# A change to a kernel

A Trainium2 kernel in Tile for eight cores. Each change is traced through the code before it is run; then its result is given, and at the end why.

## The inputs

From the reference program:

~~~python
kernel_name = 'mk_prb_d1_jaxref_r8_249ffe'
~~~

The reference program's inputs, by name, type and shape, before any split over the cores:

~~~text
L0_attn_u: bfloat16 [2, 2048, 128]
L0_attn_in_proj_w: bfloat16 [642, 128]
L0_attn_conv_w: bfloat16 [384, 1, 4]
L0_attn_conv_b: bfloat16 [384]
L0_attn_dt_bias: bfloat16 [2]
L0_attn_A_log: bfloat16 [2]
L0_attn_D_param: bfloat16 [2]
L0_attn_norm_w: bfloat16 [256]
L0_attn_out_proj_w: bfloat16 [128, 256]
L0_ffn_gate_w: bfloat16 [8, 128]
L0_ffn_w1: bfloat16 [8, 341, 128]
L0_ffn_w2: bfloat16 [8, 341, 128]
L0_ffn_w3: bfloat16 [8, 128, 341]
~~~

## The kernel

This version passes the check below.

~~~python
import contextlib
import numpy as np
import concourse.bass as bass
from concourse import mybir
BF = mybir.dt.bfloat16
F32 = mybir.dt.float32
ACT = mybir.ActivationFunctionType
ALU = mybir.AluOpType
ALL = ("core_a", "core_b", "hbm")
GROUPS = [list(range(8))]
M3 = (113, 113, 115)
CAP = 64
BUFS = {"m": 1, "h": 4, "acc0": 1, "acc1": 1, "acc2": 1}
def input_shard_spec():
    return {
        "L0_ffn_w1": (ALL, None, None),
        "L0_ffn_w2": (ALL, None, None),
        "L0_ffn_w3": (ALL, None, None),
    }
def core_table():
    t = np.zeros((8, 128, 8), np.float32)
    for r in range(8):
        j = r % 4
        t[r, :, 0] = 1.0 if j > 0 else 0.0
        t[r, :, 1] = 1.0 if j > 0 else 0.0
        t[r, :, 2] = 1.0 if j > 1 else 0.0
        t[r, :, 3] = 1.0 if j > 2 else 0.0
        t[r, :, 4] = 1.0 - t[r, :, 2]
        t[r, :, 5] = 1.0 - t[r, :, 3]
    return t
def kernel(tc, ins, outs):
    nc = tc.nc
    pe, dve, act, pool, sp = nc.tensor, nc.vector, nc.scalar, nc.gpsimd, nc.sync
    u = ins["L0_attn_u"].rearrange("b l d -> (b l) d")
    ins = {k: (v[tuple(slice(None) for _ in v.shape)]) for k, v in ins.items()}
    win = ins["L0_attn_in_proj_w"]
    pid = nc.partition_id()
    table = nc.inline_tensor(core_table(), name="core_table")
    AP = bass.AP
    with (
        tc.sbuf_pool(name="sb", bufs=1) as sb,
        tc.sbuf_pool(name="rot", bufs=3) as rot,
        tc.psum_pool(name="ps", bufs=1) as ps,
        contextlib.ExitStack() as stack,
    ):
        walls = [sb.tile([128, 8, 2 * m + 128], BF, name=f"wall{j}") for j, m in enumerate(M3)]
        sall = sb.tile([128, 8, 130], BF, name="sall")
        bigs = [sb.tile([128, 8, 256], BF, name=f"big{h}") for h in range(2)]
        cc = stack.enter_context(tc.collective(replica_groups=GROUPS, shared_outs=[t[:] for t in (*walls, sall, *bigs)], sems=6))
        ET = mybir.EngineType
        stack.enter_context(tc.manual_schedule(engines={ET.Activation, ET.Pool, ET.PE, ET.DVE, ET.SP}))
        incs = []
        def send(k, dst, src):
            incs.append(cc.remote_dma_broadcast_einops(dst[:], src, remote_sem=cc.sems[k], repeat="R p f -> S p R f"))
        def arrived(k, dst):
            cc.wait_inc(cc.sems[k], incs[k], acquire=[dst[:]])
        def bank(name, tag="m"):
            return ps.tile([128, 512], F32, name=name, tag=tag, bufs=BUFS[tag])
        def bankb(name, tag="m"):
            return ps.tile([128, 1024], BF, name=name, tag=tag, bufs=BUFS[tag])
        def bcast_row(ap1d, n):
            return ap1d.unsqueeze(0).broadcast_to([128, n])
        alog = sb.tile([128, 2], BF, name="alog")
        act.dma_start(out=alog[:], in_=bcast_row(ins["L0_attn_A_log"], 2))
        wx = sb.tile([128, 3, 128], BF, name="wx")
        act.dma_start(out=wx[:], in_=win[256:640, :].rearrange("(p j) c -> p j c", j=3))
        us = sb.tile([128, 5, 128], BF, name="us")
        pool.memset(us[:, 4, :], 0.0)
        dg = sb.tile([10, 128], BF, name="dg")
        pool.dma_start(out=dg[2:10, :], in_=ins["L0_ffn_gate_w"][:, :])
        pool.dma_start(out=dg[0:2, :], in_=win[640:642, :])
        dtb = sb.tile([128, 2], BF, name="dtb")
        act.dma_start(out=dtb[:], in_=bcast_row(ins["L0_attn_dt_bias"], 2))
        onesb = sb.tile([128, 512], BF, name="onesb")
        dve.memset(onesb[:], 1.0)
        sp.dma_start(out=us[:, 0:4, :].rearrange("p (h j) c -> p h (j c)", h=2), in_=u[bass.ds(pid * 512, 512), :].rearrange("(h p j) c -> p h (j c)", h=2, j=2))
        sp.dma_start(out=us[0:3, 4, :], in_=u[bass.ds(((pid + 7) % 8) * 512 + 509, 3), :])
        wz = sb.tile([128, 2, 128], BF, name="wz")
        w1n = sb.tile([115, 3, 128], BF, name="w1n")
        w2n = sb.tile([115, 3, 128], BF, name="w2n")
        w3n = sb.tile([128, 341], BF, name="w3n")
        for dst, src in ((w1n, ins["L0_ffn_w1"]), (w2n, ins["L0_ffn_w2"])):
            win3 = AP(tensor=src.tensor, offset=src.offset, ap=[[128, 115], [113 * 128, 3], [1, 128]])
            sp.dma_start(out=dst[:], in_=win3)
        sp.dma_start(out=w3n[:], in_=ins["L0_ffn_w3"][0, :, :])
        tab = sb.tile([128, 8], F32, name="tab")
        sp.dma_start(out=tab[:], in_=table[bass.ds(pid, 1), :, :].rearrange("o p k -> p (o k)"))
        dpar = sb.tile([128, 2], BF, name="dpar")
        sp.dma_start(out=dpar[:], in_=bcast_row(ins["L0_attn_D_param"], 2))
        nw = sb.tile([128, 2], BF, name="nw")
        sp.dma_start(out=nw[:], in_=ins["L0_attn_norm_w"].rearrange("(h p) -> p h", p=128))
        cw = sb.tile([128, 384, 4], BF, name="cw")
        sp.dma_start(out=cw[:].rearrange("p o k -> p (o k)"), in_=ins["L0_attn_conv_w"].rearrange("o a k -> (o a k)").unsqueeze(0).broadcast_to([128, 1536]))
        wo = sb.tile([128, 256], BF, name="wo")
        sp.dma_start(out=wo[:], in_=ins["L0_attn_out_proj_w"][:, :])
        cbr = sb.tile([128, 384], BF, name="cbr")
        dve.memset(cbr[:], 0.0)
        sp.dma_start(out=cbr[0:1, :], in_=ins["L0_attn_conv_b"].unsqueeze(0))
        sp.dma_start(out=wz[:], in_=win[0:256, :].rearrange("(p j) c -> p j c", j=2))
        cbc = sb.tile([128, 1], BF, name="cbc")
        for h in range(2):
            sp.dma_start(out=cbc[h * 64:(h + 1) * 64, :], in_=ins["L0_attn_conv_b"][320:384].unsqueeze(1))
        onesf = sb.tile([128, 128], F32, name="onesf")
        dve.memset(onesf[:], 1.0)
        epst = sb.tile([128, 1], F32, name="epst")
        dve.memset(epst[:], 1e-5)
        identb = sb.tile([128, 128], BF, name="identb")
        pool.affine_select(out=identb[:], in_=onesb[:, 0:128], pattern=[[1, 128]], compare_op=ALU.is_equal, fill=0.0, base=0, channel_multiplier=-1)
        identf = sb.tile([128, 128], F32, name="identf")
        pool.affine_select(out=identf[:], in_=onesf[:], pattern=[[1, 128]], compare_op=ALU.is_equal, fill=0.0, base=0, channel_multiplier=-1)
        upf = sb.tile([128, 128], F32, name="upf")
        pool.affine_select(out=upf[:], in_=onesf[:], pattern=[[1, 128]], compare_op=ALU.is_ge, fill=0.0, base=0, channel_multiplier=-1)
        wss = [sb.tile([128, 2 * m + 128], BF, name=f"ws{j}") for j, m in enumerate(M3)]
        for j, m in enumerate(M3):
            pool.memset(wss[j][96:128, 2 * m:2 * m + 128], 0.0)
        upb = sb.tile([128, 128], BF, name="upb")
        pool.affine_select(out=upb[:], in_=onesb[:, 0:128], pattern=[[1, 128]], compare_op=ALU.is_ge, fill=0.0, base=0, channel_multiplier=-1)
        iob = sb.tile([128, 128, 8], BF, name="iob")
        pool.iota(iob[:], pattern=[[1, 128], [0, 8]], base=1, channel_multiplier=0, allow_small_or_imprecise_dtypes=True)
        iota = sb.tile([128, 8], F32, name="iota")
        pool.iota(iota[:], pattern=[[1, 8]], base=0, channel_multiplier=0, allow_small_or_imprecise_dtypes=True)
        DI = sb.tile([128, 2, 128], BF, name="DI")
        for h in range(2):
            pool.tensor_tensor(out=DI[:, h, :], in0=identb[:], in1=dpar[:, h:h + 1].broadcast_to([128, 128]), op=ALU.mult)
        nw16 = sb.tile([128, 2], F32, name="nw16")
        pool.tensor_scalar(out=nw16[:], in0=nw[:], scalar1=16.0, scalar2=None, op0=ALU.mult)
        def warmup(n, tag="acc0"):
            warm = bank("warm", tag)
            for _ in range(n):
                pe.matmul(warm[:], lhsT=onesb[:, 0:128], rhs=onesb[:], start=True, stop=True)
        warmup(7)
        aneg = sb.tile([128, 2], F32, name="aneg")
        act.activation(out=aneg[:], in_=alog[:], func=ACT.Exp)
        wxT = sb.tile([128, 384], BF, name="wxT")
        wT = sb.tile([128, 4, 384], BF, name="wT")
        pwx = bankb("pwx", "h")
        for j in range(3):
            pe.transpose(pwx[:, j * 128:(j + 1) * 128], wx[:, j, :], identb[:])
        ptd = bankb("ptd", "acc1")
        dgT = sb.tile([128, 10], BF, name="dgT")
        ptu = bankb("ptu")
        for i in range(4):
            pe.transpose(ptu[:, i * 128:(i + 1) * 128], us[:, i, :], identb[:])
        uT = sb.tile([128, 512], BF, name="uT")
        unused = sb.tile([128, 1], F32, name="unused")
        act.activation(out=unused[:], in_=epst[:], func=ACT.Sqrt)
        dve.tensor_scalar(out=aneg[:], in0=aneg[:], scalar1=-1.0, scalar2=None, op0=ALU.mult)
        st6 = sb.tile([128, 5, 6], F32, name="st6")
        mv = sb.tile([128, 5, 2], F32, name="mv")
        for i in range(5):
            dve.bn_stats(st6[:, i, :], us[:, i, :])
        for i in range(5):
            dve.bn_aggr(mv[:, i, :], st6[:, i, :])
        rstd = sb.tile([128, 5], F32, name="rstd")
        pe.transpose(ptd[:, 0:10], dg[:, :], identb[0:10, 0:10])
        act.copy(wxT[:].rearrange("c (p j) -> c j p", j=3), pwx[:, 0:384].rearrange("c (j p) -> c j p", j=3))
        act.copy(uT[:], ptu[:, 0:512])
        act.copy(dgT[:], ptd[:, 0:10])
        act.activation(out=rstd[:], in_=mv[:, :, 1], func=ACT.Sqrt, bias=epst[:])
        act.activation(out=unused[:], in_=epst[:], func=ACT.Softplus)
        def expert_T(j):
            m = M3[j]
            pt = ps.tile([128, 384], BF, name=f"ptf{j}", tag=("m", "h", "acc0")[j], bufs=BUFS[("m", "h", "acc0")[j]])
            pe.transpose(pt[:, 0:m], w1n[0:m, j, :], identb[0:m, 0:m])
            pe.transpose(pt[:, 128:128 + m], w2n[0:m, j, :], identb[0:m, 0:m])
            pe.transpose(pt[0:m, 256:384], w3n[:, j * 113:j * 113 + m], identb[:])
            src = pt[:, 0:256].rearrange("p (a b) -> p a b", a=2)[:, :, 0:m]
            act.copy(wss[j][:, 0:2 * m].rearrange("p (a b) -> p a b", a=2), src)
            act.copy(wss[j][0:m, 2 * m:2 * m + 128], pt[0:m, 256:384])
        dve.reciprocal(out=rstd[:], in_=rstd[:])
        pg = bank("pg", "acc1")
        pgv = pg[:, 0:40].rearrange("p (i e) -> p i e", i=4)
        for i in range(4):
            pe.matmul(pgv[:, i, :], lhsT=uT[:, i * 128:(i + 1) * 128], rhs=dgT[:], start=True, stop=True)
        pe.matmul(pg[:, 40:50], lhsT=onesb[:, 0:128], rhs=dgT[:], start=True, stop=True)
        lg = sb.tile([128, 4, 10], F32, name="lg")
        dve.tensor_tensor(out=lg[:], in0=pg[:, 40:50].unsqueeze(1).broadcast_to([128, 4, 10]), in1=mv[:, 0:4, 0].unsqueeze(2).broadcast_to([128, 4, 10]), op=ALU.mult)
        dve.tensor_tensor(out=lg[:], in0=pgv, in1=lg[:], op=ALU.subtract)
        dve.tensor_tensor(out=lg[:], in0=lg[:], in1=rstd[:, 0:4].unsqueeze(2).broadcast_to([128, 4, 10]), op=ALU.mult)
        dtl = sb.tile([128, 2, 4], F32, name="dtl")
        dve.tensor_tensor(out=dtl[:], in0=lg[:, :, 0:2].rearrange("p i h -> p h i"), in1=dtb[:].unsqueeze(2).broadcast_to([128, 2, 4]), op=ALU.add)
        dt = sb.tile([128, 2, 4], F32, name="dt")
        act.activation(out=dt[:], in_=dtl[:], func=ACT.Softplus)
        expert_T(0)
        expert_T(1)
        expert_T(2)
        act.activation(out=unused[:], in_=epst[:], func=ACT.Exp)
        dve.tensor_tensor(out=rstd[:, 4:5], in0=rstd[:, 4:5], in1=tab[:, 0:1], op=ALU.mult)
        xn = sb.tile([128, 5, 128], BF, name="xn")
        def normed(*chunks):
            for i in chunks:
                dve.tensor_scalar(out=xn[:, i, :], in0=us[:, i, :], scalar1=mv[:, i, 0:1], scalar2=rstd[:, i:i + 1], op0=ALU.subtract, op1=ALU.mult)
        normed(4, 0, 1)
        dtA = sb.tile([128, 2, 4], F32, name="dtA")
        dve.tensor_tensor(out=dtA[:], in0=dt[:], in1=aneg[:].unsqueeze(2).broadcast_to([128, 2, 4]), op=ALU.mult)
        normed(2, 3)
        for k in range(4):
            pool.tensor_tensor(out=wT[:, k, :], in0=wxT[:], in1=cw[:, :, k], op=ALU.mult)
            if k:
                send(k - 1, walls[k - 1], wss[k - 1][:])
        DM = sb.tile([128, 2, 4, 128], BF, name="DM")
        for h in range(2):
            pool.tensor_tensor(out=DM[:, h], in0=upf[:].unsqueeze(1).broadcast_to([128, 4, 128]), in1=dt[:, h, :].unsqueeze(2).broadcast_to([128, 4, 128]), op=ALU.mult)
        cbf = sb.tile([128, 1], F32, name="cbf")
        pool.tensor_copy(cbf[:], cbc[:])
        c2w = sb.tile([128, 4, 2, 64], BF, name="c2w")
        for a in range(2):
            pool.tensor_copy(c2w[:, :, a, :], wT[:, :, 320:384])
        warmup(4, "acc2")
        pcum = bank("pcum", "acc1")
        pe.matmul(pcum[:, 0:8], lhsT=upf[:], rhs=dtA[:].rearrange("p h i -> p (h i)"), start=True, stop=True)
        cum = sb.tile([128, 2, 4], F32, name="cum")
        dve.tensor_copy(cum[:], pcum[:, 0:8].rearrange("p (h i) -> p h i", h=2))
        prs = [bank("pr"), bank("pr", "h")]
        def rows(h):
            for i in range(4):
                pe.matmul(prs[h][:, i * 128:(i + 1) * 128], lhsT=cum[:, h, i:i + 1].broadcast_to([128, 128]), rhs=identf[:], start=True, stop=True)
        rows(0)
        ptx = bankb("ptx", "acc2")
        pe.transpose(ptx[:, 512:516], xn[0:4, 4, :], identb[0:4, 0:4])
        for i in range(4):
            pe.transpose(ptx[:, i * 128:(i + 1) * 128], xn[:, i, :], identb[:])
        xT = sb.tile([128, 516], BF, name="xT")
        act.copy(xT[:, 1:4], ptx[:, 512:515])
        for h in range(2):
            act.copy(xT[:, 4 + h * 256:260 + h * 256].rearrange("c (p j) -> c j p", j=2), ptx[:, h * 256:(h + 1) * 256].rearrange("c (j p) -> c j p", j=2))
        rows(1)
        pxs = {}
        def conv_xb(i):
            px = pxs[i] = bank("px", "h" if i < 3 else "acc0")
            for k in range(4):
                pe.matmul(px[:, 0:320], lhsT=xT[:, i * 128 + k + 1:i * 128 + k + 129], rhs=wT[:, k, 0:320], start=(k == 0), stop=False)
            pe.matmul(px[:, 0:320], lhsT=onesb[:, 0:128], rhs=cbr[:, 0:320], start=False, stop=True)
        ptz = bankb("ptz", "acc0")
        for h in range(2):
            pe.transpose(ptz[:, 256 + h * 128:384 + h * 128], wo[:, h * 128:(h + 1) * 128], identb[:])
        for j in range(2):
            pe.transpose(ptz[:, j * 128:(j + 1) * 128], wz[:, j, :], identb[:])
        wzT = sb.tile([128, 256], BF, name="wzT")
        m8 = sb.tile([128, 4, 8], F32, name="m8")
        for i in range(4):
            dve.max(out=m8[:, i, :], in_=lg[:, i, 2:10])
        ed = sb.tile([128, 4], F32, name="ed")
        dve.tensor_tensor(out=ed[:], in0=m8[:, :, 1], in1=m8[:, :, 0], op=ALU.subtract)
        ix = sb.tile([128, 4, 8], mybir.dt.uint32, name="ix")
        for i in range(4):
            dve.max_index(out=ix[:, i, :], in_max=m8[:, i, :], in_values=lg[:, i, 2:10])
        ixf = sb.tile([128, 4, 2], F32, name="ixf")
        dve.tensor_copy(ixf[:], ix[:, :, 0:2])
        oh = sb.tile([128, 2, 4, 8], F32, name="oh")
        for k in range(2):
            dve.tensor_tensor(out=oh[:, k], in0=iota[:].unsqueeze(1).broadcast_to([128, 4, 8]), in1=ixf[:, :, k].unsqueeze(2).broadcast_to([128, 4, 8]), op=ALU.is_equal)
        mask = sb.tile([128, 32], BF, name="mask")
        dve.tensor_tensor(out=mask[:].rearrange("p (i e) -> p i e", i=4), in0=oh[:, 0], in1=oh[:, 1], op=ALU.add)
        pm = sb.tile([128, 4, 8], BF, name="pm")
        ovi = sb.tile([1, 1], mybir.dt.int32, name="ovi")
        def positions():
            pos = bank("pos", "acc1")
            pe.matmul(pos[:, 0:32], lhsT=upb[:], rhs=mask[:], start=True, stop=True)
            pe.matmul(pos[:, 32:64], lhsT=onesb[:, 0:128], rhs=mask[:], start=True, stop=True)
            dve.tensor_tensor(out=pm[:].rearrange("p i e -> p (i e)"), in0=pos[:, 0:32], in1=mask[:], op=ALU.mult)
            dve.tensor_reduce(out=ovi[:], in_=pos[0:1, 32:64], axis=mybir.AxisListType.X, op=ALU.max)
        P = [sb.tile([128, 2, CAP, 8], BF, name=f"P{h}") for h in range(2)]
        Pw = [sb.tile([128, 2, CAP, 8], BF, name=f"Pw{h}") for h in range(2)]
        PT = [sb.tile([128, 8, 128], BF, name=f"PT{h}") for h in range(2)]
        xg = [sb.tile([128, 2, 512], BF, name=f"xg{h}") for h in range(2)]
        def select(hf, base=0):
            for jj in range(2):
                dve.tensor_tensor(out=P[hf][:, jj], in0=iob[:, base:base + CAP, :], in1=pm[:, 2 * hf + jj, :].unsqueeze(1).broadcast_to([128, CAP, 8]), op=ALU.is_equal)
        def gather(hf, g, copy, tag="m"):
            px = bank("pgx", tag)
            pv = px[:].rearrange("c (e j s) -> c e j s", e=4, j=2)
            for jj in range(2):
                pe.matmul(pv[:, :, jj, :], lhsT=xn[:, 2 * hf + jj, :], rhs=P[hf][:, jj, :, 4 * g:4 * g + 4].rearrange("p s e -> p e s"), start=True, stop=True)
            copy(xg[hf][:, g, :], px[:])
        def weigh(hf, eng):
            for jj in range(2):
                eng.tensor_tensor(out=Pw[hf][:, jj], in0=P[hf][:, jj], in1=route[:, 2 * hf + jj, :].unsqueeze(1).broadcast_to([128, CAP, 8]), op=ALU.mult)
        def turn(hf, tag="h"):
            pt = bankb("ptp", tag)
            for e in range(8):
                pe.transpose(pt[:, e * 128:(e + 1) * 128], Pw[hf][:, :, :, e].rearrange("p j s -> p (j s)"), identb[:])
            act.copy(PT[hf][:].rearrange("p e t -> p (e t)"), pt[:])
        L = sb.tile([128, 2, 4, 128], BF, name="L")
        Ld = sb.tile([128, 2, 4, 128], BF, name="Ld")
        Ec = sb.tile([128, 4, 128], F32, name="Ec")
        for h in range(2):
            prv = prs[h][:].rearrange("p (i t) -> p i t", i=4)
            ag = rot.tile([128, 4, 128], F32, name="ag", tag="ag", bufs=2)
            dve.tensor_tensor(out=ag[:], in0=prv, in1=cum[:, h, :].unsqueeze(2).broadcast_to([128, 4, 128]), op=ALU.subtract)
            act.activation(out=Ec[h * 64:(h + 1) * 64], in_=prv[h * 64:(h + 1) * 64], func=ACT.Exp)
            act.activation(out=L[:, h], in_=ag[:], func=ACT.Exp)
        positions()
        select(0)
        act.copy(wzT[:].rearrange("c (p j) -> c j p", j=2), ptz[:, 0:256].rearrange("c (j p) -> c j p", j=2))
        woT = sb.tile([128, 2, 128], BF, name="woT")
        for h in range(2):
            act.activation(out=woT[:, h, :], in_=ptz[:, 256 + h * 128:384 + h * 128], func=ACT.Copy, scale=nw16[:, h:h + 1])
        act.activation(out=ed[:], in_=ed[:], func=ACT.Exp)
        for h in range(2):
            dve.tensor_scalar(out=L[:, h], in0=L[:, h], scalar1=1.0, scalar2=None, op0=ALU.min)
            pool.tensor_tensor(out=Ld[:, h], in0=L[:, h], in1=DM[:, h], op=ALU.mult)
        conv_xb(0)
        conv_xb(1)
        gather(0, 0, dve.tensor_copy)
        gather(0, 1, dve.tensor_copy, "h")
        tw = sb.tile([128, 2, 4], F32, name="tw")
        dve.tensor_scalar(out=tw[:, 1], in0=ed[:], scalar1=1.0, scalar2=None, op0=ALU.add)
        dve.reciprocal(out=tw[:, 0], in_=tw[:, 1])
        dve.tensor_tensor(out=tw[:, 1], in0=ed[:], in1=tw[:, 0], op=ALU.mult)
        for k in range(2):
            dve.tensor_tensor(out=oh[:, k], in0=oh[:, k], in1=tw[:, k].unsqueeze(2).broadcast_to([128, 4, 8]), op=ALU.mult)
        route = sb.tile([128, 4, 8], BF, name="route")
        dve.tensor_tensor(out=route[:], in0=oh[:, 0], in1=oh[:, 1], op=ALU.add)
        conv_xb(2)
        conv_xb(3)
        for j in range(3):
            arrived(j, walls[j])
        xB = sb.tile([128, 4, 320], BF, name="xB")
        for i in range(4):
            act.activation(out=xB[:, i, :], in_=pxs[i][:, 0:320], func=ACT.Silu)
        C2 = sb.tile([128, 512], BF, name="C2")
        def conv_c():
            pc = bank("pc", "acc2")
            for k in range(4):
                pe.matmul(pc[:], lhsT=c2w[:, k].rearrange("p a b -> p (a b)"), rhs=xT[:, k + 1:k + 513], start=(k == 0), stop=(k == 3))
            act.activation(out=C2[:], in_=pc[:], func=ACT.Silu, bias=cbf[:])
        sz = sb.tile([128, 2, 512], BF, name="sz")
        def gate_z(h, tag="m"):
            pz = bank("pz", tag)
            pe.matmul(pz[:], lhsT=wzT[:, h * 128:(h + 1) * 128], rhs=xT[:, 4:516], start=True, stop=True)
            act.activation(out=sz[:, h, :], in_=pz[:], func=ACT.Silu)
        units = [(hf, g, j) for hf in range(2) for g in range(2) for j in range(3)]
        youts = [ps.tile([128, 2, 128], F32, name=f"yout{jj}", tag=f"acc{jj + 1}", bufs=1) for jj in range(2)]
        live = {}
        ys = {}
        def first(n):
            hf, g, j = units[n]
            m, wv = M3[j], walls[j]
            p1 = bank("p1", "h")
            for e in range(4):
                pe.matmul(p1[0:m, e * 128:(e + 1) * 128], lhsT=wv[:, 4 * g + e, 0:m], rhs=xg[hf][:, g, e * 128:(e + 1) * 128], start=True, stop=True)
            s1 = rot.tile([128, 512], BF, name="s1", tag="s1", bufs=6)
            act.activation(out=s1[0:m, :], in_=p1[0:m, :], func=ACT.Silu)
            live[n] = s1
        def second(n):
            hf, g, j = units[n]
            m, wv = M3[j], walls[j]
            p2 = bank("p2", "h")
            for e in range(4):
                pe.matmul(p2[0:m, e * 128:(e + 1) * 128], lhsT=wv[:, 4 * g + e, m:2 * m], rhs=xg[hf][:, g, e * 128:(e + 1) * 128], start=True, stop=True)
            a = rot.tile([128, 512], BF, name="a", tag="a", bufs=4)
            dve.tensor_tensor(out=a[0:m, :], in0=live[n][0:m, :], in1=p2[0:m, :], op=ALU.mult)
            live[n] = a
        def third(n):
            hf, g, j = units[n]
            m, wv = M3[j], walls[j]
            if j == 0:
                ys[hf, g] = bank("y", "acc0")
            y, a = ys[hf, g], live.pop(n)
            for e in range(4):
                pe.matmul(y[:, e * 128:(e + 1) * 128], lhsT=a[0:m, e * 128:(e + 1) * 128], rhs=wv[0:m, 4 * g + e, 2 * m:2 * m + 128],
                          start=(j == 0 and e == 0), stop=(j == 2), skip_group_check=True)
        def keep(hf, g, copy):
            ysb = rot.tile([128, 512], BF, name="ysb", tag="ysb", bufs=4)
            copy(ysb[:], ys[hf, g][:])
            ys[hf, g] = ysb
        def combine(hf, g, opens=False):
            ysb = ys.pop((hf, g))
            for e in range(4):
                for jj in range(2):
                    r = slice(jj * 64, (jj + 1) * 64)
                    pe.matmul(youts[jj][:, hf, :], lhsT=PT[hf][r, 4 * g + e, :], rhs=ysb[r, e * 128:(e + 1) * 128],
                              start=(opens and e == 0), stop=True, skip_group_check=True)
        def spill(hf):
            select(hf, CAP)
            weigh(hf, pool)
            turn(hf)
            for g in range(2):
                gather(hf, g, act.copy)
                for j in range(3):
                    n = units.index((hf, g, j))
                    first(n)
                    second(n)
                    third(n)
                keep(hf, g, act.copy)
                combine(hf, g)
        o = outs[0].rearrange("b l d -> (b l) d").rearrange("(r h p j) c -> h p r (j c)", r=8, h=2, j=2)
        def finish_half(hf):
            res = sb.tile([128, 2, 128], BF, name=f"res{hf}")
            for jj in range(2):
                dve.tensor_tensor(out=res[:, jj, :], in0=t1[:, 2 * hf + jj], in1=youts[jj][:, hf, :], op=ALU.add)
            send(4 + hf, bigs[hf], res[:].rearrange("p j c -> p (j c)"))
        def store_half(hf):
            arrived(4 + hf, bigs[hf])
            for q in range(2):
                sp.dma_start(out=o[hf][:, 4 * q:4 * q + 4, :], in_=bigs[hf][:, 4 * q:4 * q + 4, :])
        BT = sb.tile([64, 512], BF, name="BT")
        Bw = sb.tile([128, 4, 2, 64], BF, name="Bw")
        Mt = sb.tile([128, 2, 4, 128], BF, name="Mt")
        R = sb.tile([128, 3, 128], F32, name="R")
        pay = sb.tile([128, 130], BF, name="pay")
        pp = sb.tile([128, 4], F32, name="pp")
        S4 = sb.tile([128, 512], F32, name="S4")
        G = sb.tile([128, 4, 128], BF, name="G")
        R16 = sb.tile([128, 3, 128], BF, name="R16")
        CP = sb.tile([128, 512], BF, name="CP")
        CE = sb.tile([128, 512], BF, name="CE")
        sel = sb.tile([128, 3, 130], BF, name="sel")
        cf = sb.tile([128, 4], F32, name="cf")
        sin = sb.tile([128, 128], F32, name="sin")
        sinb = sb.tile([128, 128], BF, name="sinb")
        yg = sb.tile([128, 2, 512], BF, name="yg")
        sq = sb.tile([128, 2, 512], BF, name="sq")
        rr = sb.tile([128, 4], F32, name="rr")
        rsx = sb.tile([128, 4], F32, name="rsx")
        rsg = sb.tile([128, 4], mybir.dt.int32, name="rsg")
        rst = sb.tile([128, 4], F32, name="rst")
        t1 = sb.tile([128, 4, 128], F32, name="t1")
        held = {}
        def bt():
            ptb = bankb("ptb", "h")
            for i in range(4):
                pe.transpose(ptb[0:64, i * 128:(i + 1) * 128], xB[:, i, 256:320], identb[:])
            act.copy(BT[:], ptb[0:64, 0:512])
        def weighted_b():
            for h in range(2):
                dve.tensor_tensor(out=Bw[:, :, h, :], in0=xB[:, :, 256:320], in1=Ld[:, h, :, 127].unsqueeze(2).broadcast_to([128, 4, 64]), op=ALU.mult)
        def decays():
            dve.memset(pp[:, 0:1], 1.0)
            dve.tensor_copy(pp[:, 1:2], Ec[:, 0, 127:128])
            for i in range(1, 3):
                dve.tensor_tensor(out=pp[:, i + 1:i + 2], in0=pp[:, i:i + 1], in1=Ec[:, i, 127:128], op=ALU.mult)
            dve.tensor_tensor(out=pay[:, 128:130].bitcast(F32), in0=pp[:, 3:4], in1=Ec[:, 3, 127:128], op=ALU.mult)
        def state_products():
            psS = bank("psS")
            for i in range(4):
                for h in range(2):
                    pe.matmul(psS[h * 64:(h + 1) * 64, i * 128:(i + 1) * 128], lhsT=Bw[:, i, h, :], rhs=xB[:, i, h * 128:(h + 1) * 128], start=True, stop=True)
            act.copy(S4[:], psS[:])
        def states():
            dve.tensor_copy(R[:, 0, :], S4[:, 0:128])
            for i in range(1, 4):
                dst = R[:, i, :] if i < 3 else pay[:, 0:128]
                dve.scalar_tensor_tensor(out=dst, in0=R[:, i - 1, :], scalar=Ec[:, i, 127:128], in1=S4[:, i * 128:(i + 1) * 128], op0=ALU.mult, op1=ALU.add)
            send(3, sall, pay[:])
        def scaled_c():
            pool.tensor_tensor(out=CE[:], in0=C2[:], in1=Ec[:].rearrange("p i t -> p (i t)"), op=ALU.mult)
        def carried_c():
            pool.tensor_copy(R16[:], R[:])
            pool.tensor_tensor(out=CP[:].rearrange("p (i t) -> p i t", i=4), in0=CE[:].rearrange("p (i t) -> p i t", i=4), in1=pp[:].unsqueeze(2).broadcast_to([128, 4, 128]), op=ALU.mult)
        def gram():
            pgm = bank("pgm", "h")
            for i in range(4):
                pe.matmul(pgm[:, i * 128:(i + 1) * 128], lhsT=BT[:, i * 128:(i + 1) * 128], rhs=C2[0:64, i * 128:(i + 1) * 128], start=True, stop=True)
            act.copy(G[:].rearrange("p i t -> p (i t)"), pgm[:])
        def mix(h):
            dve.tensor_tensor(out=Mt[:, h], in0=Ld[:, h], in1=G[:], op=ALU.mult)
            pool.tensor_tensor(out=Mt[:, h], in0=Mt[:, h], in1=DI[:, h, :].unsqueeze(1).broadcast_to([128, 4, 128]), op=ALU.add)
        def carry_in():
            dve.tensor_copy(sel[:], sall[:, bass.ds((pid // 4) * 4, 3), :])
            selD = sel[:, :, 128:130].bitcast(F32)
            pool.tensor_scalar(out=cf[:, 3:4], in0=selD[:, 1, :], scalar1=tab[:, 2:3], scalar2=tab[:, 4:5], op0=ALU.mult, op1=ALU.add)
            pool.tensor_scalar(out=cf[:, 2:3], in0=selD[:, 2, :], scalar1=tab[:, 3:4], scalar2=tab[:, 5:6], op0=ALU.mult, op1=ALU.add)
            pool.tensor_scalar(out=cf[:, 1:2], in0=cf[:, 2:3], scalar1=tab[:, 2:3], scalar2=None, op0=ALU.mult)
            pool.tensor_scalar(out=cf[:, 0:1], in0=cf[:, 2:3], scalar1=cf[:, 3:4], scalar2=tab[:, 1:2], op0=ALU.mult, op1=ALU.mult)
        def carry_mix():
            dve.tensor_scalar(out=sin[:], in0=sel[:, 0, 0:128], scalar1=cf[:, 0:1], scalar2=None, op0=ALU.mult)
            dve.scalar_tensor_tensor(out=sin[:], in0=sel[:, 1, 0:128], scalar=cf[:, 1:2], in1=sin[:], op0=ALU.mult, op1=ALU.add)
            dve.scalar_tensor_tensor(out=sinb[:], in0=sel[:, 2, 0:128], scalar=tab[:, 3:4], in1=sin[:], op0=ALU.mult, op1=ALU.add)
        def local_outputs(h):
            py = held[h] = bank("py", ("m", "h")[h])
            hs = slice(h * 64, (h + 1) * 64)
            for i in range(4):
                pe.matmul(py[:, i * 128:(i + 1) * 128], lhsT=xB[:, i, h * 128:(h + 1) * 128], rhs=Mt[:, h, i, :], start=(i == 0), stop=False, skip_group_check=True)
            for i in range(1, 4):
                pe.matmul(py[:, i * 128:(i + 1) * 128], lhsT=R16[hs, i - 1, :], rhs=CE[hs, i * 128:(i + 1) * 128], start=False, stop=False, skip_group_check=True)
        def carried_outputs(h):
            hs = slice(h * 64, (h + 1) * 64)
            pe.matmul(held[h][:], lhsT=sinb[hs, :], rhs=CP[hs, :], start=False, stop=True, skip_group_check=True)
            dve.tensor_tensor(out=yg[:, h, :], in0=held[h][:], in1=sz[:, h, :], op=ALU.mult)
            if h:
                act.activation(out=sq[:, h, :], in_=yg[:, h, :], func=ACT.Square)
            else:
                pool.tensor_tensor(out=sq[:, h, :], in0=yg[:, h, :], in1=yg[:, h, :], op=ALU.mult)
        def square_sums():
            pss = held["pss"] = bank("pss", "h")
            sqv = sq[:].rearrange("p h (q t j) -> p h q j t", q=2, j=2)
            for i in range(4):
                for h in range(2):
                    pe.matmul(pss[:, i:i + 1], lhsT=sqv[:, h, i // 2, i % 2, :], rhs=onesb[:, 0:1], start=(h == 0), stop=(h == 1))
            dve.tensor_scalar(out=rsx[:], in0=pss[:, 0:4], scalar1=256e-5, scalar2=None, op0=ALU.add)
            dve.tensor_scalar(out=rsg[:], in0=rsx[:].bitcast(mybir.dt.int32), scalar1=1, scalar2=None, op0=ALU.logical_shift_right)
            dve.tensor_scalar(out=rr[:].bitcast(mybir.dt.int32), in0=rsg[:], scalar1=-1.0, scalar2=float(0x5F3759DF), op0=ALU.mult, op1=ALU.add)
        def newton():
            for _ in range(2):
                pool.tensor_tensor(out=rst[:], in0=rr[:], in1=rr[:], op=ALU.mult)
                pool.tensor_tensor(out=rst[:], in0=rst[:], in1=rsx[:], op=ALU.mult)
                pool.tensor_scalar(out=rst[:], in0=rst[:], scalar1=-0.5, scalar2=1.5, op0=ALU.mult, op1=ALU.add)
                pool.tensor_tensor(out=rr[:], in0=rr[:], in1=rst[:], op=ALU.mult)
        def project():
            pm = held["pm"] = bank("pm")
            ygv = yg[:].rearrange("p h (q t j) -> p h q j t", q=2, j=2)
            for i in range(4):
                for h in range(2):
                    pe.matmul(pm[:, i * 128:(i + 1) * 128], lhsT=ygv[:, h, i // 2, i % 2, :], rhs=woT[:, h, :], start=(h == 0), stop=(h == 1))
        def residual():
            for i in range(4):
                dve.scalar_tensor_tensor(out=t1[:, i, :], in0=held["pm"][:, i * 128:(i + 1) * 128], scalar=rr[:, i:i + 1], in1=us[:, i, :], op0=ALU.mult, op1=ALU.add)
        weigh(0, pool)
        select(1)
        first(0)
        conv_c()
        bt()
        first(1)
        weighted_b()
        state_products()
        decays()
        scaled_c()
        second(0)
        first(2)
        gram()
        states()
        second(1)
        first(3)
        mix(0)
        carried_c()
        arrived(3, sall)
        plan = {
            0: [lambda: gather(1, 0, dve.tensor_copy, "h"), lambda: gate_z(0)],
            1: [carry_in, lambda: mix(1), lambda: gate_z(1, "h"), lambda: weigh(1, pool)],
            2: [lambda: gather(1, 1, dve.tensor_copy), lambda: keep(0, 0, act.copy)],
            3: [carry_mix, lambda: turn(0, "m")],
            4: [lambda: local_outputs(0), lambda: carried_outputs(0)],
            5: [lambda: combine(0, 0, True), lambda: keep(0, 1, act.copy), lambda: local_outputs(1), lambda: carried_outputs(1)],
            6: [lambda: turn(1)],
            7: [lambda: combine(0, 1), square_sums, project],
            8: [newton, lambda: keep(1, 0, act.copy)],
            10: [residual, lambda: combine(1, 0)],
            11: [lambda: keep(1, 1, act.copy), lambda: combine(1, 1)],
        }
        for n in range(12):
            if n + 4 < 12:
                first(n + 4)
            if n + 2 < 12:
                second(n + 2)
            third(n)
            for f in plan.get(n, ()):
                f()
            if n == 7:
                over = nc.values_load(ovi[0:1, 0:1], engines=(ET.Activation, ET.Pool, ET.PE, ET.DVE), min_val=0, max_val=128)
        with tc.If(over > CAP, preferred_fallthrough_block=False):
            spill(0)
            spill(1)
        for hf in range(2):
            finish_half(hf)
        for hf in range(2):
            store_half(hf)
~~~

## The check

Each version is built for the chip and then run in the instruction-level simulator with its race detector on. The run must end, and the outputs must be finite and agree with the reference within bounds. A version can fail by a data race, a semaphore race, a deadlock, NaN or inf, wrong values, a read of memory that it has not written, or a refusal by the build. The simulator fills memory that was never written with NaN and refuses most reads of bytes that still belong to an earlier tile. Tile gives a tile its slot at its first write; tiles of one tag take their slots in the order in which the code first writes them, while other ready work may be reordered; a deadlock over slots is found when the kernel is built.

## Change 1, to the kernel above

~~~diff
--- before.py
+++ after.py
@@ -85,12 +85,12 @@
         sp.dma_start(out=w3n[:], in_=ins["L0_ffn_w3"][0, :, :])
         tab = sb.tile([128, 8], F32, name="tab")
         sp.dma_start(out=tab[:], in_=table[bass.ds(pid, 1), :, :].rearrange("o p k -> p (o k)"))
+        cw = sb.tile([128, 384, 4], BF, name="cw")
+        sp.dma_start(out=cw[:].rearrange("p o k -> p (o k)"), in_=ins["L0_attn_conv_w"].rearrange("o a k -> (o a k)").unsqueeze(0).broadcast_to([128, 1536]))
+        nw = sb.tile([128, 2], BF, name="nw")
+        sp.dma_start(out=nw[:], in_=ins["L0_attn_norm_w"].rearrange("(h p) -> p h", p=128))
         dpar = sb.tile([128, 2], BF, name="dpar")
         sp.dma_start(out=dpar[:], in_=bcast_row(ins["L0_attn_D_param"], 2))
-        nw = sb.tile([128, 2], BF, name="nw")
-        sp.dma_start(out=nw[:], in_=ins["L0_attn_norm_w"].rearrange("(h p) -> p h", p=128))
-        cw = sb.tile([128, 384, 4], BF, name="cw")
-        sp.dma_start(out=cw[:].rearrange("p o k -> p (o k)"), in_=ins["L0_attn_conv_w"].rearrange("o a k -> (o a k)").unsqueeze(0).broadcast_to([128, 1536]))
         wo = sb.tile([128, 256], BF, name="wo")
         sp.dma_start(out=wo[:], in_=ins["L0_attn_out_proj_w"][:, :])
         cbr = sb.tile([128, 384], BF, name="cbr")
@@ -119,11 +119,6 @@
         pool.iota(iob[:], pattern=[[1, 128], [0, 8]], base=1, channel_multiplier=0, allow_small_or_imprecise_dtypes=True)
         iota = sb.tile([128, 8], F32, name="iota")
         pool.iota(iota[:], pattern=[[1, 8]], base=0, channel_multiplier=0, allow_small_or_imprecise_dtypes=True)
-        DI = sb.tile([128, 2, 128], BF, name="DI")
-        for h in range(2):
-            pool.tensor_tensor(out=DI[:, h, :], in0=identb[:], in1=dpar[:, h:h + 1].broadcast_to([128, 128]), op=ALU.mult)
-        nw16 = sb.tile([128, 2], F32, name="nw16")
-        pool.tensor_scalar(out=nw16[:], in0=nw[:], scalar1=16.0, scalar2=None, op0=ALU.mult)
         def warmup(n, tag="acc0"):
             warm = bank("warm", tag)
             for _ in range(n):
@@ -198,6 +193,8 @@
             pool.tensor_tensor(out=wT[:, k, :], in0=wxT[:], in1=cw[:, :, k], op=ALU.mult)
             if k:
                 send(k - 1, walls[k - 1], wss[k - 1][:])
+        nw16 = sb.tile([128, 2], F32, name="nw16")
+        pool.tensor_scalar(out=nw16[:], in0=nw[:], scalar1=16.0, scalar2=None, op0=ALU.mult)
         DM = sb.tile([128, 2, 4, 128], BF, name="DM")
         for h in range(2):
             pool.tensor_tensor(out=DM[:, h], in0=upf[:].unsqueeze(1).broadcast_to([128, 4, 128]), in1=dt[:, h, :].unsqueeze(2).broadcast_to([128, 4, 128]), op=ALU.mult)
@@ -211,6 +208,16 @@
         pe.matmul(pcum[:, 0:8], lhsT=upf[:], rhs=dtA[:].rearrange("p h i -> p (h i)"), start=True, stop=True)
         cum = sb.tile([128, 2, 4], F32, name="cum")
         dve.tensor_copy(cum[:], pcum[:, 0:8].rearrange("p (h i) -> p h i", h=2))
+        ptz = bankb("ptz", "acc0")
+        for h in range(2):
+            pe.transpose(ptz[:, 256 + h * 128:384 + h * 128], wo[:, h * 128:(h + 1) * 128], identb[:])
+        for j in range(2):
+            pe.transpose(ptz[:, j * 128:(j + 1) * 128], wz[:, j, :], identb[:])
+        wzT = sb.tile([128, 256], BF, name="wzT")
+        act.copy(wzT[:].rearrange("c (p j) -> c j p", j=2), ptz[:, 0:256].rearrange("c (j p) -> c j p", j=2))
+        woT = sb.tile([128, 2, 128], BF, name="woT")
+        for h in range(2):
+            act.activation(out=woT[:, h, :], in_=ptz[:, 256 + h * 128:384 + h * 128], func=ACT.Copy, scale=nw16[:, h:h + 1])
         prs = [bank("pr"), bank("pr", "h")]
         def rows(h):
             for i in range(4):
@@ -231,12 +238,6 @@
             for k in range(4):
                 pe.matmul(px[:, 0:320], lhsT=xT[:, i * 128 + k + 1:i * 128 + k + 129], rhs=wT[:, k, 0:320], start=(k == 0), stop=False)
             pe.matmul(px[:, 0:320], lhsT=onesb[:, 0:128], rhs=cbr[:, 0:320], start=False, stop=True)
-        ptz = bankb("ptz", "acc0")
-        for h in range(2):
-            pe.transpose(ptz[:, 256 + h * 128:384 + h * 128], wo[:, h * 128:(h + 1) * 128], identb[:])
-        for j in range(2):
-            pe.transpose(ptz[:, j * 128:(j + 1) * 128], wz[:, j, :], identb[:])
-        wzT = sb.tile([128, 256], BF, name="wzT")
         m8 = sb.tile([128, 4, 8], F32, name="m8")
         for i in range(4):
             dve.max(out=m8[:, i, :], in_=lg[:, i, 2:10])
@@ -292,10 +293,6 @@
             act.activation(out=L[:, h], in_=ag[:], func=ACT.Exp)
         positions()
         select(0)
-        act.copy(wzT[:].rearrange("c (p j) -> c j p", j=2), ptz[:, 0:256].rearrange("c (j p) -> c j p", j=2))
-        woT = sb.tile([128, 2, 128], BF, name="woT")
-        for h in range(2):
-            act.activation(out=woT[:, h, :], in_=ptz[:, 256 + h * 128:384 + h * 128], func=ACT.Copy, scale=nw16[:, h:h + 1])
         act.activation(out=ed[:], in_=ed[:], func=ACT.Exp)
         for h in range(2):
             dve.tensor_scalar(out=L[:, h], in0=L[:, h], scalar1=1.0, scalar2=None, op0=ALU.min)
@@ -334,22 +331,22 @@
         youts = [ps.tile([128, 2, 128], F32, name=f"yout{jj}", tag=f"acc{jj + 1}", bufs=1) for jj in range(2)]
         live = {}
         ys = {}
-        def first(n):
+        def first(n, tag="h"):
             hf, g, j = units[n]
             m, wv = M3[j], walls[j]
-            p1 = bank("p1", "h")
+            p1 = bank("p1", tag)
             for e in range(4):
                 pe.matmul(p1[0:m, e * 128:(e + 1) * 128], lhsT=wv[:, 4 * g + e, 0:m], rhs=xg[hf][:, g, e * 128:(e + 1) * 128], start=True, stop=True)
-            s1 = rot.tile([128, 512], BF, name="s1", tag="s1", bufs=6)
+            s1 = rot.tile([128, 512], BF, name="s1", tag="s1" + tag, bufs=BUFS[tag] + 2)
             act.activation(out=s1[0:m, :], in_=p1[0:m, :], func=ACT.Silu)
             live[n] = s1
-        def second(n):
+        def second(n, tag="h"):
             hf, g, j = units[n]
             m, wv = M3[j], walls[j]
-            p2 = bank("p2", "h")
+            p2 = bank("p2", tag)
             for e in range(4):
                 pe.matmul(p2[0:m, e * 128:(e + 1) * 128], lhsT=wv[:, 4 * g + e, m:2 * m], rhs=xg[hf][:, g, e * 128:(e + 1) * 128], start=True, stop=True)
-            a = rot.tile([128, 512], BF, name="a", tag="a", bufs=4)
+            a = rot.tile([128, 512], BF, name="a", tag="a" + tag, bufs=BUFS[tag])
             dve.tensor_tensor(out=a[0:m, :], in0=live[n][0:m, :], in1=p2[0:m, :], op=ALU.mult)
             live[n] = a
         def third(n):
@@ -361,8 +358,8 @@
             for e in range(4):
                 pe.matmul(y[:, e * 128:(e + 1) * 128], lhsT=a[0:m, e * 128:(e + 1) * 128], rhs=wv[0:m, 4 * g + e, 2 * m:2 * m + 128],
                           start=(j == 0 and e == 0), stop=(j == 2), skip_group_check=True)
-        def keep(hf, g, copy):
-            ysb = rot.tile([128, 512], BF, name="ysb", tag="ysb", bufs=4)
+        def keep(hf, g, copy, tag="ysb", bufs=4):
+            ysb = rot.tile([128, 512], BF, name="ysb", tag=tag, bufs=bufs)
             copy(ysb[:], ys[hf, g][:])
             ys[hf, g] = ysb
         def combine(hf, g, opens=False):
@@ -375,15 +372,15 @@
         def spill(hf):
             select(hf, CAP)
             weigh(hf, pool)
-            turn(hf)
+            turn(hf, "m")
             for g in range(2):
                 gather(hf, g, act.copy)
                 for j in range(3):
                     n = units.index((hf, g, j))
-                    first(n)
-                    second(n)
+                    first(n, "m")
+                    second(n, "m")
                     third(n)
-                keep(hf, g, act.copy)
+                keep(hf, g, act.copy, "ysm", 1)
                 combine(hf, g)
         o = outs[0].rearrange("b l d -> (b l) d").rearrange("(r h p j) c -> h p r (j c)", r=8, h=2, j=2)
         def finish_half(hf):
@@ -447,7 +444,6 @@
         def scaled_c():
             pool.tensor_tensor(out=CE[:], in0=C2[:], in1=Ec[:].rearrange("p i t -> p (i t)"), op=ALU.mult)
         def carried_c():
-            pool.tensor_copy(R16[:], R[:])
             pool.tensor_tensor(out=CP[:].rearrange("p (i t) -> p i t", i=4), in0=CE[:].rearrange("p (i t) -> p i t", i=4), in1=pp[:].unsqueeze(2).broadcast_to([128, 4, 128]), op=ALU.mult)
         def gram():
             pgm = bank("pgm", "h")
@@ -494,10 +490,9 @@
             dve.tensor_scalar(out=rr[:].bitcast(mybir.dt.int32), in0=rsg[:], scalar1=-1.0, scalar2=float(0x5F3759DF), op0=ALU.mult, op1=ALU.add)
         def newton():
             for _ in range(2):
-                pool.tensor_tensor(out=rst[:], in0=rr[:], in1=rr[:], op=ALU.mult)
-                pool.tensor_tensor(out=rst[:], in0=rst[:], in1=rsx[:], op=ALU.mult)
-                pool.tensor_scalar(out=rst[:], in0=rst[:], scalar1=-0.5, scalar2=1.5, op0=ALU.mult, op1=ALU.add)
-                pool.tensor_tensor(out=rr[:], in0=rr[:], in1=rst[:], op=ALU.mult)
+                dve.tensor_tensor(out=rst[:], in0=rr[:], in1=rr[:], op=ALU.mult)
+                dve.scalar_tensor_tensor(out=rst[:], in0=rst[:], scalar=-0.5, in1=rsx[:], op0=ALU.mult, op1=ALU.mult)
+                dve.scalar_tensor_tensor(out=rr[:], in0=rst[:], scalar=1.5, in1=rr[:], op0=ALU.add, op1=ALU.mult)
         def project():
             pm = held["pm"] = bank("pm")
             ygv = yg[:].rearrange("p h (q t j) -> p h q j t", q=2, j=2)
@@ -507,6 +502,9 @@
         def residual():
             for i in range(4):
                 dve.scalar_tensor_tensor(out=t1[:, i, :], in0=held["pm"][:, i * 128:(i + 1) * 128], scalar=rr[:, i:i + 1], in1=us[:, i, :], op0=ALU.mult, op1=ALU.add)
+        DI = sb.tile([128, 2, 128], BF, name="DI")
+        for h in range(2):
+            pool.tensor_tensor(out=DI[:, h, :], in0=identb[:], in1=dpar[:, h:h + 1].broadcast_to([128, 128]), op=ALU.mult)
         weigh(0, pool)
         select(1)
         first(0)
@@ -524,19 +522,19 @@
         second(1)
         first(3)
         mix(0)
-        carried_c()
+        pool.tensor_copy(R16[:], R[:])
         arrived(3, sall)
         plan = {
             0: [lambda: gather(1, 0, dve.tensor_copy, "h"), lambda: gate_z(0)],
-            1: [carry_in, lambda: mix(1), lambda: gate_z(1, "h"), lambda: weigh(1, pool)],
-            2: [lambda: gather(1, 1, dve.tensor_copy), lambda: keep(0, 0, act.copy)],
-            3: [carry_mix, lambda: turn(0, "m")],
-            4: [lambda: local_outputs(0), lambda: carried_outputs(0)],
-            5: [lambda: combine(0, 0, True), lambda: keep(0, 1, act.copy), lambda: local_outputs(1), lambda: carried_outputs(1)],
-            6: [lambda: turn(1)],
-            7: [lambda: combine(0, 1), square_sums, project],
-            8: [newton, lambda: keep(1, 0, act.copy)],
-            10: [residual, lambda: combine(1, 0)],
+            1: [carry_in, carried_c, lambda: mix(1), lambda: gate_z(1, "h"), lambda: weigh(1, pool)],
+            2: [lambda: gather(1, 1, dve.tensor_copy), lambda: keep(0, 0, act.copy), carry_mix],
+            3: [lambda: turn(0, "m")],
+            4: [lambda: local_outputs(0), lambda: carried_outputs(0), lambda: local_outputs(1), lambda: carried_outputs(1)],
+            5: [lambda: combine(0, 0, True), lambda: keep(0, 1, act.copy)],
+            6: [square_sums, project, newton],
+            7: [lambda: turn(1), lambda: combine(0, 1)],
+            8: [residual, lambda: keep(1, 0, act.copy)],
+            10: [lambda: combine(1, 0)],
             11: [lambda: keep(1, 1, act.copy), lambda: combine(1, 1)],
         }
         for n in range(12):
@@ -547,12 +545,14 @@
             third(n)
             for f in plan.get(n, ()):
                 f()
-            if n == 7:
+            if n == 5:
                 over = nc.values_load(ovi[0:1, 0:1], engines=(ET.Activation, ET.Pool, ET.PE, ET.DVE), min_val=0, max_val=128)
+            if n == 8:
+                with tc.If(over > CAP, preferred_fallthrough_block=False):
+                    spill(0)
+                finish_half(0)
         with tc.If(over > CAP, preferred_fallthrough_block=False):
-            spill(0)
             spill(1)
-        for hf in range(2):
-            finish_half(hf)
+        finish_half(1)
         for hf in range(2):
             store_half(hf)
~~~

### Trace

**Step 1. Inventory, in diff order.**
- The SP loads of `cw`, `nw`, `dpar` swap order.
- `DI` and `nw16` leave the early Pool section. `nw16` now follows the `wT` loop, and `DI` sits just before `weigh(0, pool)`.
- `ptz` (tag acc0), `wzT` and `woT` move ahead of `prs`/`rows(0)`.
- `first`/`second` take a tag. SBUF tags become `s1h`(6), `ah`(4), `s1m`(3), `am`(1).
- `keep` takes tag and bufs, and spill uses `ysm`(1).
- `spill` uses bank m for `turn`, `first`, `second`.
- `carried_c` loses the `R16` copy, which now runs in its old place. The `CP` product moves to plan 1.
- `newton` moves from Pool to DVE in three operations.
- The plan is reshuffled, and `values_load` is at n == 5.
- `spill(0)` and `finish_half(0)` run at n == 8; `spill(1)` and `finish_half(1)` follow the loop.

**Step 2. Moved small operands.**
Does each reader still follow its writer? `nw16` reads `nw`, loaded by SP far above. Its only reader, `scale=nw16[:, h:h + 1]`, comes after it in the text. `DI` is read only in `mix`, called first as `mix(0)` after the new `DI` block, and `identb` and `dpar` exist by then. The Python name is bound before the closure runs. Nothing is read unwritten.

Could Act waiting on Pool's `nw16` form a cycle? Pool must first finish the four `wT` products and the three sends, which need `wxT` and `wss`. Act writes both earlier, in the `wxT` copy and the three `expert_T` calls. There is no edge from those back to `woT`.

**Step 3. ptz on acc0.**
The acc0 order is warm, `ptf2`, `ptz`, px of `conv_xb(3)`, then the y banks; that order did not change. `ptf2` is read by Act in `expert_T(2)`, before `ptz` is written. `ptz` is read by `act.copy(wzT…)` and the two `woT` activations, now right behind the transposes. `conv_xb(3)` is later still. The transposes read `wo` and `wz`, both loaded by SP above. Columns 0..511 are written and 0..511 are read.

**Step 4. Rotation of s1, a and y in the main loop.**
Take n=0: `first(4)`, `second(2)`, `third(0)`. Live s1 are units 2, 3, 4 against six slots; live a are 0, 1, 2 against four. At n=7: `first(11)`, `second(9)`, `third(7)`, so the counts are the same. At n=8: `second(10)` and `third(8)` leave a of 9 and 10, and s1 of 11, in `ah` and `s1h`.

Bank h tiles are each consumed by Act or DVE in the lines following their matmuls: p1, p2, gather, gate_z, `py` of head 1 at n=4, `pss` at n=6, `turn(1)` at n=7. None waits for a reader behind a later h allocation.

**Step 5. The single m bank.**
From the loop on, the writes are: `gate_z(0)` at 0, gather(1,1) at 2, `turn(0,"m")` at 3, `py` of head 0 at 4, `pm` at 6, spill at 8 and again after the loop. Is `pm` still held when another m tile is first written? Its readers are `residual` in plan 8; plan 7 uses h in `turn(1)`, and `combine` uses `youts`. Plan 8 runs before the `if n == 8` block, so spill's `turn(0,"m")` comes after the last reader. At n=4 `py` of head 0 is read by `dve.tensor_tensor(out=yg[:, h, :]…` in `carried_outputs(0)`, ahead of `project`. There is no cycle over m.

**Step 6. spill(0) in the middle of the loop.**
Does it collide with unfinished units?
- `live` keys written are 0..5; keys 9, 10, 11 remain untouched.
- acc0: `ys[1,0]` ends with `third(8)`, and `keep(1, 0, act.copy)` is in plan 8, before the If. Spill's y of (0,0) and (0,1) are each copied by `keep(..., "ysm", 1)` before the next. Unit 9 opens acc0 afterwards with `start=(j == 0 and e == 0)`.
- `P[0]`, `Pw[0]`, `PT[0]`, `xg[0]` are overwritten. Their main readers are units 0..5 (first and second finished by n=3), `turn(0)` at 3, `combine(0,0)` at 5 and `combine(0,1)` at 7. All are earlier.
- `am` has one slot: `second` writes, `third` reads, then the next unit writes, in that order. `ysm` is read by `combine` before the next `keep`.

SBUF grows by about five 1 KiB tiles; the named tiles are far below the limit.

**Step 7. youts.**
`youts[jj]` holds both halves in one bank. `combine(0, 0, True)` sets start at e = 0, clearing the bits of the whole bank over all four quadrants. The Trainium skill's PSUM page says later matmuls without that flag overwrite where the bit is clear and add where it is set. Columns of hf=1 are first written at n=10, so they overwrite and then add; columns of hf=0 accumulate at 5, 7 and in spill(0). No second clear occurs.

The new access is DVE in `finish_half(0)` reading `youts[jj][:, 0, :]` while PE soon writes `youts[jj][:, 1, :]` in `combine(1, 0)`: same bank, different columns. The PSUM page makes such overlap a collision. Both go through one tile, and Tile serializes two engines on one bank within a tensor, so the later PE write waits for the DVE read.

**Step 8. t1 and rr.**
`finish_half(0)` reads `t1[:, 0:2]`, written by `residual` in plan 8. `residual` reads `rr`, finished by `newton` in plan 6 after `square_sums`. The values: rst = rr², rst = (−0.5·rr²)·x, rr = (rst + 1.5)·rr, twice. That is the old iteration. The outputs alias inputs element for element, all fp32 in SBUF, legal on DVE.

**Step 9. Carry path.**
`R16` is copied after `states()` writes R. `CP` (plan 1) reads `CE` from `scaled_c` and `pp` from `decays`. `carry_mix` at 2 needs `sel` and `cf` from plan 1. `carried_outputs` at 4 needs `sinb` and `CP`. Both `sq` halves are written at 4 and read at 6. `pp` is not rewritten.

Can DVE's wait at plan 1 for `sall` stall other cores? Each core's `send(3, …)` is issued in `states()`, before `carry_in`, so no core needs a later step to send.

**Step 10. Sends and semaphores.**
The appends to `incs` run 0, 1, 2, 3, then `finish_half(0)` as 4 and `finish_half(1)` as 5. These match `cc.sems[4 + hf]` and `incs[k]`. Neither send sits inside an If. `res0` and `res1`, `bigs[0]` and `bigs[1]` are separate. `store_half` waits on both after the loop.

**Step 11. over.**
`ovi` is written in `positions()`, long before n == 5. The value feeds two Ifs on the four engines that loaded it. How the builder keeps the register to the second If is not shown; nothing printed rewrites it.

**Step 12. Weighing.**
No fault was found. The riskiest new access is DVE's read of `youts[jj][:, hf, :]` at n = 8 beside the later `combine(1, 0)`. It is closed by the shared `youts` tile, whose bank dependency is tracked. The remaining doubt is the conditional block inside the loop with slots live across it; the separate tags `s1m`, `am`, `ysm` and bank m keep it apart. The forecast is a pass.

Verdict before the run: it passes the check (chance of passing: 87 in 100).

### Result

The version passed the check.

## Why change 1 passed

A near version deadlocked:

~~~text
concourse.bass_interp.DeadlockException: Deadlock detected!
Tile s1_864 (needed by I-840, BassTileConditionalBlock from kernel.py::551) is waiting for a slot of tag 's1' (without tag= or offset=, a tile's tag is its name) of pool 'rot' (bufs=6); only 1 of that tag's slots is held (by s1_792), but this control-flow block can't start until as many are free as its body uses.
If the tiles on a line above must be live at the same time, raise bufs= for their tag or give some of them another tag.
Core 0, ins I-994, InstTensorTensor from kernel.py::389 deadlocked waiting for instruction I-991, InstMatmult from kernel.py::370 to complete in instruction I-994
[cut]
~~~

From that version to this one:

~~~diff
--- before.py
+++ after.py
@@ -332,20 +332,20 @@
         live = {}
         ys = {}
-        def first(n):
+        def first(n, tag="h"):
             hf, g, j = units[n]
             m, wv = M3[j], walls[j]
-            p1 = bank("p1", "h")
+            p1 = bank("p1", tag)
             for e in range(4):
                 pe.matmul(p1[0:m, e * 128:(e + 1) * 128], lhsT=wv[:, 4 * g + e, 0:m], rhs=xg[hf][:, g, e * 128:(e + 1) * 128], start=True, stop=True)
-            s1 = rot.tile([128, 512], BF, name="s1", tag="s1", bufs=6)
+            s1 = rot.tile([128, 512], BF, name="s1", tag="s1" + tag, bufs=BUFS[tag] + 2)
             act.activation(out=s1[0:m, :], in_=p1[0:m, :], func=ACT.Silu)
             live[n] = s1
-        def second(n):
+        def second(n, tag="h"):
             hf, g, j = units[n]
             m, wv = M3[j], walls[j]
-            p2 = bank("p2", "h")
+            p2 = bank("p2", tag)
             for e in range(4):
                 pe.matmul(p2[0:m, e * 128:(e + 1) * 128], lhsT=wv[:, 4 * g + e, m:2 * m], rhs=xg[hf][:, g, e * 128:(e + 1) * 128], start=True, stop=True)
-            a = rot.tile([128, 512], BF, name="a", tag="a", bufs=4)
+            a = rot.tile([128, 512], BF, name="a", tag="a" + tag, bufs=BUFS[tag])
             dve.tensor_tensor(out=a[0:m, :], in0=live[n][0:m, :], in1=p2[0:m, :], op=ALU.mult)
             live[n] = a
@@ -359,6 +359,6 @@
                 pe.matmul(y[:, e * 128:(e + 1) * 128], lhsT=a[0:m, e * 128:(e + 1) * 128], rhs=wv[0:m, 4 * g + e, 2 * m:2 * m + 128],
                           start=(j == 0 and e == 0), stop=(j == 2), skip_group_check=True)
-        def keep(hf, g, copy):
-            ysb = rot.tile([128, 512], BF, name="ysb", tag="ysb", bufs=4)
+        def keep(hf, g, copy, tag="ysb", bufs=4):
+            ysb = rot.tile([128, 512], BF, name="ysb", tag=tag, bufs=bufs)
             copy(ysb[:], ys[hf, g][:])
             ys[hf, g] = ysb
@@ -373,13 +373,13 @@
             select(hf, CAP)
             weigh(hf, pool)
-            turn(hf)
+            turn(hf, "m")
             for g in range(2):
                 gather(hf, g, act.copy)
                 for j in range(3):
                     n = units.index((hf, g, j))
-                    first(n)
-                    second(n)
+                    first(n, "m")
+                    second(n, "m")
                     third(n)
-                keep(hf, g, act.copy)
+                keep(hf, g, act.copy, "ysm", 1)
                 combine(hf, g)
         o = outs[0].rearrange("b l d -> (b l) d").rearrange("(r h p j) c -> h p r (j c)", r=8, h=2, j=2)
~~~

The riskiest place is the first `with tc.If(over > CAP, preferred_fallthrough_block=False):`, now inside the loop at `if n == 8:`. By then `first(9)`, `first(10)`, `first(11)`, `second(9)` and `second(10)` have been issued, so `live` holds `a` of units 9 and 10 and `s1` of unit 11. Their readers, `third(9)`, `third(10)` and `second(11)`, come after the block.

The near version's message states the rule: the block "can't start until as many are free as its body uses". One spill makes six `s1` tiles (two groups, three units), and tag `s1` had `bufs=6`; with one slot held by `s1_792`, which is unit 11's because no other `s1` has its reader after the block, only five could be free. The reader that would free it stands behind the block, hence the cycle.

`tag="s1" + tag, bufs=BUFS[tag] + 2` closes this: the spill's tiles go to `s1m` (three slots), used nowhere else, while unit 11 stays in `s1h`. `tag="a" + tag`, `"ysm", 1`, and the `"m"` arguments give the spill's `a` and `ysb` tiles and its `p1`, `p2` and `turn` banks other tags too; the message names only `s1`. Bank m is free there: `residual`, the last reader of `pm`, precedes the block. In the starting kernel `spill(0)` stood after the loop, with no main-loop reader left behind it.

On a chip. No chip run of this version is shown, and a pass in the simulator leaves that open.

The trace in hindsight. The forecast was right. Steps 5 and 12 decided it: bank m is free after `residual`, and the spill's own tags keep it apart from the slots live across the block, among them those that step 4 places in `ah` and `s1h`. Step 6 tested key, bank and buffer reuse but not the condition that, as the message puts it for tag `s1`, the block "can't start until as many are free as its body uses"; step 12 named the slots live across the block and the tags that protect them, yet ranked the `youts` read as riskiest. Step 6's "about five 1 KiB tiles" holds: `s1m` 3, `am` 1, `ysm` 1. Step 4's "Live s1 are units 2, 3, 4" is the peak within n=0: the `s1` of unit 2 is held until `second(2)` has read it, after which 3 and 4 remain. The pass shows that the build accepts `over` in the second If, which was step 11's doubt; whether either block's body ran is not shown.

To carry over. When a conditional block moves into a software-pipelined loop under `manual_schedule`, count for each tag the slots held by tiles that its body does not use and whose readers come after the block, and, where there are any, check that the rest are as many as the tiles its body uses, or that its body has tags of its own.
